# A change to a kernel

A Trainium2 kernel in Tile for eight cores. Each change is traced through the code before it is run; then its result is given, and at the end why.

## The inputs

From the reference program:

~~~python
kernel_name = 'mk_hybrid_d1_jaxref_r8_e00b52'
~~~

The reference program's inputs, by name, type and shape, before any split over the cores:

~~~text
L0_attn_a_x: bfloat16 [8, 512, 128]
L0_attn_a_w_qkv: bfloat16 [3072, 128]
L0_attn_a_w_fproj: bfloat16 [64, 32]
L0_attn_a_b_fproj: bfloat16 [64]
L0_attn_a_w_out: bfloat16 [128, 1024]
L0_attn_a_b_out: bfloat16 [128]
L0_attn_b_wq: bfloat16 [128, 128]
L0_attn_b_bq: bfloat16 [128]
L0_attn_b_wk: bfloat16 [128, 128]
L0_attn_b_bk: bfloat16 [128]
L0_attn_b_wv: bfloat16 [128, 128]
L0_attn_b_bv: bfloat16 [128]
L0_attn_b_wo: bfloat16 [128, 128]
L0_attn_b_bo: bfloat16 [128]
L0_ffn_w1: bfloat16 [512, 128]
L0_ffn_b1: bfloat16 [512]
L0_ffn_w2: bfloat16 [128, 512]
L0_ffn_b2: bfloat16 [128]
~~~

## The kernel

This version passes the check below. Parts that the changes do not touch are left out, as marked.

~~~python
import numpy as np
import ml_dtypes
from concourse import mybir
from concourse.libnrt import PhysicalAddress
from concourse.replica_groups import get_dma_mask_from_physical, logical_to_physical_core_id
BF = mybir.dt.bfloat16
F32 = mybir.dt.float32
ACT = mybir.ActivationFunctionType
ALU = mybir.AluOpType
AX = mybir.AxisListType
def input_shard_spec():
    return {"L0_attn_a_x": (("core_a", "core_b", "hbm"), None, None)}
C_ID, C_COS, C_SIN, C_FOUR, C_KM, C_VM, C_JM, C_M4, C_E0 = 0, 128, 640, 1152, 1664, 1728, 1856, 2112, 2116
C_VM2 = 2628
C_END = 2756
R_B1, R_BO, R_B2, R_BBO, R_BQ, R_BK, R_BV, R_END = 0, 512, 640, 768, 896, 1024, 1152, 1280
def _consts():
# ... lines 18 to 31 left out
    for p in range(128):
        for h in range(16):
            if p // 8 == h:
                c[p, C_KM + h * 4:C_KM + h * 4 + 4] = 1.0
    for h in range(16):
        for j in range(4):
            c[h * 4 + j, C_VM + h * 8:C_VM + h * 8 + 8] = 1.0
    for t in range(4):
        for h in range(16):
            for j in range(4):
                if j > t:
                    c[:, C_JM + t * 64 + h * 4 + j] = -1e30
    for h in range(16):
        for j in range(2):
            c[h * 2 + j, C_VM2 + h * 8:C_VM2 + h * 8 + 8] = 1.0
    c[0, C_E0:C_E0 + 512] = 1.0
    for p in range(128):
        c[p, C_M4 + (p // 8) % 4] = 1.0
    return c.astype(np.float32).astype(ml_dtypes.bfloat16)
def _routes(arm):
    first, node = arm.logical - arm.logical % 8, int(arm) // 128
    phys = [logical_to_physical_core_id(first + r, node) for r in range(8)]
# ... lines 54 to 70 stand in the diff
    g = lambda n: ins["L0_" + n]
    PE, V, S, G = nc.tensor, nc.vector, nc.scalar, nc.gpsimd
    EN = mybir.EngineType
    ctab = nc.inline_tensor(_consts())
    with tc.sbuf_pool(name="w", bufs=1) as wp, tc.sbuf_pool(name="rot", bufs=3) as rp, \
            tc.sbuf_pool(name="pt", bufs=2) as ptp, tc.sbuf_pool(name="sm", bufs=4) as sp, \
            tc.psum_pool(name="ps", bufs=2) as pp:
        tiles = {}
        def T(shape, dt, name):
            if name not in tiles:
                tiles[name] = wp.tile(shape, dt, name=name)
            return tiles[name]
        table = [None, None]
        def load_table(name):
            if table[1] is None:
                table[0] = S.preload_act_table_set(name).ins
            else:
                with tc.issue_after(table[1]):
                    table[0] = S.preload_act_table_set(name).ins
        def act(*a, **k):
            if table[0] is None:
                table[1] = S.activation(*a, **k).ins
            else:
                with tc.issue_after(table[0]):
                    table[1] = S.activation(*a, **k).ins
# ... lines 96 to 105 left out
        for i in range(2):
            nc.gpsimd.dma_start(out=wfT[32:33, i], in_=g("attn_a_b_fproj")[:].unsqueeze(0))
# ... lines 108 to 110 left out
        nc.sync.dma_start(out=c[:, C_KM:C_END], in_=ctab[:, C_KM:C_END])
        woaT = T([128, 8, 128], BF, "woaT")
        wbT = T([128, 4, 128], BF, "wbT")
# ... lines 114 to 117 left out
        for i, n in enumerate(("wq", "wk", "wv", "wo")):
            nc.sync.dma_start_transpose(out=wbT[:, i:i + 1], in_=g("attn_b_" + n)[:, :])
# ... lines 120 to 129 left out
        mean1 = T([128, 1], BF, "mean1")
        V.memset(mean1[:], 1.0 / 128)
        rz = T([128, R_END], BF, "rz")
        V.memset(rz[:], 0.0)
        va = T([128, 4, 16, 65], BF, "va")
        V.memset(va[:, :, :, 64:65], 1.0)
        vb = T([128, 4, 16, 9], BF, "vb")
        V.memset(vb[:, :, :, 8:9], 1.0)
        for n, o, w in (("ffn_b1", R_B1, 512), ("attn_a_b_out", R_BO, 128), ("ffn_b2", R_B2, 128), ("attn_b_bo", R_BBO, 128),
                        ("attn_b_bq", R_BQ, 128), ("attn_b_bk", R_BK, 128), ("attn_b_bv", R_BV, 128)):
            nc.sync.dma_start(out=rz[0:1, o:o + w], in_=g(n)[:].unsqueeze(0))
        e0 = c[:, C_E0:C_E0 + 512]
        ident = c[:, C_ID:C_ID + 128]
        cos, sin = c[:, C_COS:C_COS + 512], c[:, C_SIN:C_SIN + 512]
        def ps(tag, dt=F32):
            n = {"s": 2048, "p": 1024, "o": 1024}[tag] // (2 if dt == F32 else 1)
            return pp.tile([128, n], dt, name=tag, tag=tag)
        def stats(xt, cs):
            st = sp.tile([128, 4, 6], F32, name="st")
            for t in cs:
                V.bn_stats(out=st[:, t], in_=xt[:, t])
            return st
        def aggregate(st, cs):
            mv = sp.tile([128, 4, 2], F32, name="mv")
            for t in cs:
# ... lines 155 to 182 left out
        def copy(eng, o, i):
            if eng is S:
                S.copy(out=o, in_=i)
            else:
                eng.tensor_copy(out=o, in_=i)
# ... lines 188 to 192 left out
        rsum = T([128, 128], F32, "rsum")
        ri_all = rsum[:, 0:64].rearrange("p (h t e) -> p h t e", t=4, e=1)
        def warm(n, tag="s", cols=512):
            pz = ps(tag)
            for i in range(n):
                PE.matmul(pz[:, 0:cols], lhsT=zz[:, 0:128], rhs=zz[:, 0:cols], start=True, stop=True)
# ... lines 199 to 215 left out
        def proj(p, j, tag="p"):
# ... lines 217 to 219 left out
            pq = ps(tag)
# ... lines 221 to 233 left out
        def project(p, j):
            d = rope_tiles(p, ("qs", "rt")) if j == 0 else rope_t[p]
            pq = ps("p")
# ... lines 237 to 253 left out
        def scores(p, jt):
# ... lines 255 to 257 left out
            pss = ps("s")
# ... lines 259 to 262 left out
            act(pts[p][:, jt].rearrange("p a b -> p (a b)"), pss[:], ACT.Exp, scale=0.125)
        scaling = []
        def attend_finish(hh):
            pov = pos[hh][:, 0:260].rearrange("p (i e) -> p i e", e=65)
            V.reciprocal(out=ri_all[:, hh], in_=pov[:, :, 64:65])
            scaling.append((hh, pov))
        def attend_scale():
            for hh, pov in scaling:
                V.tensor_tensor(out=oa[:, hh // 2, :, 64 * (hh % 2):64 * (hh % 2) + 64], in0=pov[:, :, 0:64],
                                in1=ri_all[:, hh].to_broadcast([128, 4, 64]), op=ALU.mult)
            del scaling[:]
        def attend(p, h, its):
# ... lines 275 to 277 left out
            po = pos[hh]
            for it in its:
                for jt in range(4):
                    PE.matmul(po[:, it * 65:it * 65 + 65], lhsT=pts[p][:, jt, h, it * 128:(it + 1) * 128],
# ... lines 282 to 301 left out
        m4x = T([128, 4, 128], BF, "m4x")
        perm = T([128, 4, 96], BF, "perm")
        def late_mask():
            G.memset(perm[:].rearrange("p a b -> p (a b)"), 0.0)
            G.tensor_copy(out=perm[:, :, 32:64], in_=ident.rearrange("p (q s) -> p s q", s=4))
            G.tensor_copy(out=m4x[:], in_=c[:, C_M4:C_M4 + 4].unsqueeze(2).to_broadcast([128, 4, 128]))
        def late_w1():
            w1f = w1[:].rearrange("p a b -> p (a b)")
            V.tensor_reduce(out=al1[:], in_=w1[:], axis=AX.X, op=ALU.add, apply_absolute_value=True)
            V.tensor_scalar(out=al1[:], in0=al1[:], scalar1=1.0 / 128, scalar2=None, op0=ALU.mult)
            V.tensor_scalar(out=sa[:], in0=w1f, scalar1=0.0, scalar2=None, op0=ALU.is_gt)
            V.tensor_scalar(out=sb[:], in0=w1f, scalar1=0.0, scalar2=None, op0=ALU.is_lt)
            V.tensor_tensor(out=s1[:], in0=sa[:], in1=sb[:], op=ALU.subtract)
        def scale_w1():
            for b in range(4):
                V.tensor_scalar(out=s1[:, b * 128:(b + 1) * 128], in0=s1[:, b * 128:(b + 1) * 128],
                                scalar1=al1[:, b:b + 1], scalar2=None, op0=ALU.mult)
# ... lines 319 to 322 left out
        def late_w2():
            V.tensor_reduce(out=al2[:], in_=w2[:], axis=AX.X, op=ALU.add, apply_absolute_value=True)
            V.tensor_scalar(out=al2[:], in0=al2[:], scalar1=1.0 / 512, scalar2=None, op0=ALU.mult)
            V.tensor_scalar(out=sa[:], in0=w2[:], scalar1=0.0, scalar2=al2[:], op0=ALU.is_gt, op1=ALU.mult)
            V.tensor_scalar(out=sb[:], in0=w2[:], scalar1=0.0, scalar2=al2[:], op0=ALU.is_lt, op1=ALU.mult)
            V.tensor_tensor(out=s2[:], in0=sa[:], in1=sb[:], op=ALU.subtract)
        oT = T([128, 8, 4, 128], BF, "oT")
        def o_transposes(ps_, tag="p"):
            pw_ = ps(tag, BF)
            for i, p in enumerate(ps_):
                for t in range(4):
                    k = i * 4 + t
                    PE.transpose(pw_[:, k * 128:(k + 1) * 128], oa[:, p, t], ident)
# ... lines 336 to 339 left out
        def out_start():
            del yacc[:]
            for h in range(2):
                yacc.append(ps("p"))
                for i in range(2):
                    PE.matmul(yacc[h][:, i * 128:(i + 1) * 128], lhsT=e0[:, 0:128], rhs=rz[:, R_BO:R_BO + 128],
                              start=i == 0, stop=False, skip_group_check=True)
        def out_proj(p, ts=(0, 1, 2, 3)):
# ... lines 348 to 353 stand in the diff
                PE.matmul(pv[:, n * 512:(n + 1) * 512], lhsT=xT[:, t * 128:(t + 1) * 128],
                          rhs=wT[:, 2, 512 * n:512 * n + 512], start=True, stop=True)
            S.copy(out=va[:, t, :, 0:64], in_=pv[:].rearrange("p (h d) -> p h d", d=64))
        fill = {
# ... lines 358 to 364 stand in the diff
            22: [late_mask],
            23: [late_w1],
            24: [scale_w1, transpose_w1],
            25: [lambda: out_proj(2), late_w2],
            26: [transpose_w2, lambda: out_proj(3)],
            27: [lambda: G.memset(every[:].rearrange("p h r e -> p (h r e)").bitcast(F32), 0.0)],
            28: [lambda: None, lambda: o_transposed(4)],
            30: [lambda: None, lambda: o_transposed(6, 1)],
# ... lines 373 to 381 left out
        ALL = {EN.PE, EN.DVE, EN.Activation, EN.Pool}
        with tc.manual_schedule(engines=ALL | {EN.SP}):
            warm(6)
# ... lines 385 to 387 left out
            act(lv[:], mv[:, :, 1], ACT.Ln, bias=eps[:])
            act(rs[:], lv[:], ACT.Exp, scale=-0.5)
            pr = ps("o", BF)
            PE.transpose(pr[0:32, 0:64], wf[:], ident[0:64, 0:64])
            S.copy(out=wfT[0:32], in_=pr[0:32, 0:64].unsqueeze(1).to_broadcast([32, 2, 64]))
            apply(xn1, x, mv, rs, range(4))
            rotate_w(0, S)
            warm(3)
            pst = ps("o", BF)
            for t in range(4):
                PE.transpose(pst[:, t * 128:(t + 1) * 128], xn1[:, t], ident)
# ... lines 399 to 401 left out
            S.copy(out=fT[:], in_=pf[:])
            rotate_w(1, G)
# ... lines 404 to 411 left out
            for i in range(32):
# ... lines 413 to 420 left out
                elif p == 7 and j < 2:
                    attend(6, j, (0, 1, 2, 3))
                elif p == 7:
                    attend_scale()
                    attend_by_key(7, j - 2)
                for f in todo:
                    f()
            attend_by_key(7, 2)
            out_proj(4)
            out_proj(5)
            attend_by_key(7, 3)
            for h in range(2):
                ts = slice(2 * h, 2 * h + 2)
# ... lines 434 to 451 stand in the diff
        x3b = T([128, 4, 128], BF, "x3b")
        y = T([64, 2, 512], BF, "y")
        hT = T([128, 4, 512], BF, "hT")
        def half_of(a, h):
# ... lines 456 to 472 stand in the diff
                PE.matmul(py[:, i * 128:(i + 1) * 128], lhsT=e0[:, 0:128], rhs=rz[:, R_B2:R_B2 + 128], start=i == 0, stop=False, skip_group_check=True)
            return py
        def down(py, h, b):
            for i in range(2):
                t = 2 * h + i
                PE.matmul(py[:, i * 128:(i + 1) * 128], lhsT=hT[:, b, t * 128:(t + 1) * 128], rhs=w2T[:, b * 128:(b + 1) * 128],
                          start=False, stop=b == 3, skip_group_check=True)
        def down_end(py, h):
            V.tensor_tensor(out=half_of(x2, h), in0=py[:, 0:256], in1=half_of(x1, h), op=ALU.add)
        def final_start(h):
            py = ps("o")
            for st in range(4):
                o = py[0:64, st * 128:(st + 1) * 128]
                PE.matmul(o, lhsT=e0[:, 0:64], rhs=rz[:, R_B2:R_B2 + 128], start=st == 0, stop=False, skip_group_check=True)
                for i in range(2):
                    PE.matmul(o, lhsT=perm[:, st, 32 - 32 * i:96 - 32 * i], rhs=x3b[:, 2 * h + i], start=False, stop=False, skip_group_check=True)
            return py
        def final(nT, h):
            ffn_up(nT, h, (0, 1, 2, 3))
            py = final_start(h)
            for b in range(4):
                final_down(py, h, b)
            V.tensor_copy(out=y[:, h, 0:256], in_=py[0:64, 0:256])
            S.copy(out=y[:, h, 256:512], in_=py[0:64, 256:512])
        def final_down(py, h, b):
            for st in range(4):
                PE.matmul(py[0:64, st * 128:(st + 1) * 128], lhsT=hT[:, b, 256 * h + st:256 * h + 256:4], rhs=w2T[:, b * 128:(b + 1) * 128],
                          start=False, stop=b == 3, skip_group_check=True)
        SC = 1.0 / float(np.sqrt(8.0))
        kT = T([128, 512], BF, "kT")
# ... lines 503 to 518 stand in the diff
            for i in range(8):
                r = slice(32 * (gg * 2 + i // 4), 32 * (gg * 2 + i // 4) + 32)
                PE.matmul(pss[:, i * 128:(i + 1) * 128], lhsT=qx[r, i % 4, cs], rhs=kT[r, cs], start=True, stop=True)
            ms = sp.tile([128, 8, 1], F32, name="ms")
            psv = pss[:].rearrange("p (h s) -> p h s", s=128)
            V.tensor_reduce(out=ms[:, :, 0], in_=psv, axis=AX.X, op=ALU.max)
            sf = sp.tile([128, 8, 128], F32, name="sf")
            V.tensor_tensor(out=sf[:], in0=psv, in1=ms[:].to_broadcast([128, 8, 128]), op=ALU.subtract)
            pe = sp.tile([128, 8, 128], BF, name="pe")
            act(pe[:], sf[:], ACT.Exp, scale=SC)
            pw_ = ps("o", BF)
            for i in range(8):
                PE.transpose(pw_[:, i * 128:(i + 1) * 128], pe[:, i], ident)
            V.tensor_copy(out=pbs[:, ch, gg * 8:gg * 8 + 8].rearrange("p h t -> p (h t)"), in_=pw_[:])
        okc = T([128, 128], F32, "okc")
        okb = T([128, 128], BF, "okb")
        cnt = T([1, 1], F32, "cnt")
        bad = T([1, 1], mybir.dt.int32, "bad")
        def check(cs):
            V.tensor_scalar(out=okc[:, cs], in0=rsum[:, cs], scalar1=1e-20, scalar2=1e20, op0=ALU.max, op1=ALU.min)
            V.tensor_tensor(out=okb[:, cs], in0=okc[:, cs], in1=rsum[:, cs], op=ALU.is_equal)
        xmb = T([128, 4], BF, "xmb")
        inter = [{n: T(shape, dt, n + str(h)) for n, shape, dt in (
            ("km", [128, 2 * h + 2], BF), ("kmx", [128, 16, 2 * h + 2], BF), ("xm16", [128, 16, 2 * h + 2], BF),
# ... lines 543 to 642 stand in the diff
                xc, xn, xT_ = (T([128, 4, 128], BF, n + "c"), T([128, 4, 128], BF, n + "n"), T([128, 512], BF, n + "T"))
                r2 = rs[:, cs[0]:cs[-1] + 1]
                m = len(cs)
                def bn():
                    for t in cs:
                        V.bn_stats(out=st[:, t], in_=xt[:, t])
                def ag():
                    for t in cs:
                        V.bn_aggr(out=mv[:, t], in_=st[:, t])
                def ce():
                    for t in cs:
                        V.tensor_scalar(out=xc[:, t], in0=xt[:, t], scalar1=mv[:, t, 0:1], scalar2=None, op0=ALU.subtract)
                def sl():
                    for t in cs:
                        V.tensor_scalar(out=xn[:, t], in0=xc[:, t], scalar1=rs[:, t:t + 1], scalar2=None, op0=ALU.mult)
                def tr():
                    tl[k] = ps("o", BF)
                    for i, t in enumerate(cs):
                        PE.transpose(tl[k][:, i * 128:(i + 1) * 128], xn[:, t], ident)
                add("bn" + k, "DVE", 202 * m, deps, bn)
                add("ag" + k, "DVE", 127 * m - 52, ["bn" + k], ag)
                add("ep" + k, "DVE", 70, ["ag" + k], lambda: V.tensor_scalar(
                    out=r2, in0=mv[:, cs[0]:cs[-1] + 1, 1], scalar1=1e-5, scalar2=None, op0=ALU.add))
                add("pw" + k, "Pool", 345 + 160 * m, ["ep" + k], lambda: G.tensor_tensor(out=r2, in0=r2, in1=half[:, 0:m], op=ALU.pow))
                add("ce" + k, "DVE", 196 * m, ["ag" + k], ce)
                add("sl" + k, "DVE", 163 * m, ["pw" + k, "ce" + k], sl)
                add("tr" + k, "PE", 107 * m, ["sl" + k], tr, alloc="o")
                cp("ct" + k, "tr" + k, 128 * m, xT_[:, 128 * cs[0]:128 * cs[-1] + 128], lambda: tl[k][:, 0:128 * m], True)
                return "ct" + k
            def ups(w, nT, h, deps, gelu_dep):
                cols = slice(256 * h, 256 * h + 256)
                for b in range(4):
                    k, tag = "%s%d%d" % (w, h, b), "sp"[b % 2]
                    def up(b=b, k=k, tag=tag):
                        tl[k] = ps(tag)
# ... lines 678 to 697 stand in the diff
                for b in range(4):
                    add("dn%d%d" % (h, b), "PE", 214, ["gef%d%d" % (h, b), "ds%d" % h], lambda h=h, b=b: down(tl["d%d" % h], h, b))
                add("x2%d" % h, "DVE", 335, ["dn%d%d" % (h, b) for b in range(4)], lambda h=h: down_end(tl["d%d" % h], h), frees=["ds%d" % h])
            add("chA", "DVE", 364, ["x10"], lambda: check(slice(0, 64)))
            add("exp", "ACT", 1283, ["gef1%d" % b for b in range(4)], lambda: load_table("natural_log_exp_and_others"))
            bT = T([128, 512], BF, "bT")
            for h in range(2):
                hs = str(h)
# ... lines 706 to 733 stand in the diff
                cp("cm" + hs, "m" + hs, 2, xmb[:, 2 * h:2 * h + 2], lambda h=h: tl["m%d" % h][:, 0:2])
                for t in (2 * h, 2 * h + 1):
                    for gg in range(2):
                        k = "%d%d" % (t, gg)
                        if exact:
                            add("e" + k, "PE", 1, ["ck" + hs, "mk%d" % t, "exp"], lambda t=t, gg=gg: exact_scores_b(t, gg))
                            continue
# ... lines 741 to 752 stand in the diff
                d, J, hs, ms = inter[h], 2 * h + 2, str(h), ["cm%d" % i for i in range(h + 1)]
# ... lines 754 to 760 stand in the diff
                        t = 2 * h + i
                        mask = c[:, C_JM + 64 * t:C_JM + 64 * t + 64].rearrange("p (h j) -> p h j", j=4)[:, :, 0:J]
                        biased(tl["is%d" % h][:, i * 16 * J:(i + 1) * 16 * J], qT[:, t * 128:(t + 1) * 128], d["kmx"][:].rearrange("p h j -> p (h j)"), e0[:, 0:128], mask)
                def psi(h=h, J=J):
# ... lines 765 to 779 stand in the diff
                add("is" + hs, "PE", 260, ["kx" + hs, "cq" + hs], isc, alloc="p")
                add("mx" + hs, "DVE", w, ["is" + hs], lambda d=d, psi=psi: V.tensor_reduce(out=d["mx"][:, :, 0], in_=psi(), axis=AX.X, op=ALU.max))
                add("si" + hs, "DVE", w, ["mx" + hs], lambda d=d, psi=psi, J=J: V.tensor_tensor(
                    out=d["si"][:], in0=psi(), in1=d["mx"][:].to_broadcast([128, 32, J]), op=ALU.subtract), frees=["is" + hs])
                add("ie" + hs, "ACT", 150 + 50 * h, ["si" + hs, "exp"], lambda h=h: inter_exp(h))
                add("su" + hs, "DVE", w, ["ie" + hs], lambda d=d: V.tensor_reduce(out=d["su"][:, :, 0], in_=d["si"][:], axis=AX.X, op=ALU.add))
                add("rc" + hs, "DVE", 269, ["su" + hs], lambda d=d: V.reciprocal(out=d["su"][:], in_=d["su"][:]))
                add("ai" + hs, "DVE", w, ["rc" + hs], lambda d=d, J=J: V.tensor_tensor(
# ... lines 788 to 794 stand in the diff
                lambda: load_table("gelu_apprx_tanh_and_others"))
            for t in range(4):
                ts, h = str(t), t // 2
                rb = rsum[:, 64 + 16 * t:80 + 16 * t].unsqueeze(2)
                def pov(t=t):
                    return tl["in%d" % t][:, 0:144].rearrange("p (h e) -> p h e", e=9)
                def inp(t=t):
                    tl["in%d" % t] = ps("o")
                    for hd in range(16):
                        PE.matmul(tl["in%d" % t][:, hd * 9:hd * 9 + 9], lhsT=pbs[:, t, hd], rhs=vb[:, t, hd], start=True, stop=True)
                def bop(t=t, d=inter[h]):
                    tl["bo%d" % t] = ps("p")
                    o = tl["bo%d" % t][:, 0:128]
                    PE.matmul(o, lhsT=ob[:, t].rearrange("p h d -> p (h d)"), rhs=ident, start=True, stop=False)
                    PE.matmul(o, lhsT=d["vmx"][:], rhs=d["aT"][:, (t % 2) * 128:(t % 2) * 128 + 128], start=False, stop=True)
                def rbp(t=t):
                    tl["rb%d" % t] = ps("o")
                    biased(tl["rb%d" % t][:, 0:128], obT[:, t], wbT[:, 3], e0[:, 0:128], rz[:, R_BBO:R_BBO + 128])
                add("in" + ts, "PE", 540, ["e%d0" % t, "e%d1" % t, "cv%d" % h], inp, alloc="o")
                add("ir" + ts, "DVE", 165, ["in" + ts], lambda pov=pov, rb=rb: V.reciprocal(out=rb, in_=pov()[:, :, 8:9]))
# ... lines 815 to 821 stand in the diff
            add("chB", "DVE", 364, ["ir%d" % t for t in range(4)], lambda: check(slice(64, 128)))
            def cntp():
                tl["cnt"] = ps("p")
                PE.matmul(tl["cnt"][0:1, 0:128], lhsT=ones[:], rhs=okb[:], start=True, stop=True)
            add("cnt", "PE", 107, ["chA", "chB"], cntp, alloc="p")
            add("ccnt", "DVE", 198, ["cnt"], lambda: V.tensor_reduce(out=cnt[:], in_=tl["cnt"][0:1, 0:128], axis=AX.X, op=ALU.add), frees=["cnt"])
            add("bad", "DVE", 69, ["ccnt"], lambda: V.tensor_scalar(out=bad[:], in0=cnt[:], scalar1=float(128 * 128), scalar2=None, op0=ALU.is_lt))
            gT = T([128, 512], BF, "gT")
            g0 = ln("g", x3, (0, 1), ["x30", "x31"], "0")
            g1 = [ln("g", x3, (t,), ["x3%d" % t], str(t)) for t in (2, 3)]
            def fs(h):
                tl["y%d" % h] = final_start(h)
            add("fs0", "PE", 1200, ["x3b0", "x3b1"], lambda: fs(0), alloc="o")
            ups("g", gT, 0, [g0], ["gelu2"])
            for b in range(4):
                add("fd%d" % b, "PE", 428, ["geg0%d" % b, "fs0"], lambda b=b: final_down(tl["y0"], 0, b))
            add("yv", "DVE", 331, ["fd%d" % b for b in range(4)], lambda: V.tensor_copy(out=y[:, 0, 0:256], in_=tl["y0"][0:64, 0:256]), frees=["fs0"])
            add("ya", "ACT", 264, ["fd%d" % b for b in range(4)], lambda: S.copy(out=y[:, 0, 256:512], in_=tl["y0"][0:64, 256:512]), frees=["fs0"])
            for n in list(tasks) if exact else ORDER:
                if n in tasks:
                    tasks[n]()
                else:
                    warm(int(n[2:]), n[1], 128)
# ... lines 845 to 847 left out
        flag = nc.values_load(bad[0:1, 0:1], engines=(EN.PE, EN.DVE, EN.Activation, EN.Pool, EN.SP), min_val=0, max_val=1)
# ... lines 849 to 861 left out
        with tc.collective(replica_groups=[list(range(8))], shared_outs=[every[:]], sems=2) as cc:
# ... lines 863 to 867 left out
            with fast.Else():
                table[1] = None
                load_table("natural_log_exp_and_others")
                queue[0] = S
                for p in range(8):
# ... lines 873 to 882 left out
                    for h in range(2):
                        r = slice(h * 64, h * 64 + 64)
                        for it in range(4):
                            pss = ps("s")
                            PE.matmul(pss[:, 0:512], lhsT=qk[r, 0, it * 128:(it + 1) * 128], rhs=qk[r, 1], start=True, stop=True)
                            ms = sp.tile([128, 1], F32, name="ma")
                            V.tensor_reduce(out=ms[:], in_=pss[:, 0:512], axis=AX.X, op=ALU.max)
                            V.tensor_scalar(out=ms[:], in0=ms[:], scalar1=-0.125, scalar2=None, op0=ALU.mult)
                            pe = sp.tile([128, 4, 128], BF, name="pa")
                            act(pe[:].rearrange("p a b -> p (a b)"), pss[:, 0:512], ACT.Exp, scale=0.125, bias=ms[:])
                            pw_ = ps("p", BF)
                            for jt in range(4):
                                PE.transpose(pw_[:, jt * 128:(jt + 1) * 128], pe[:, jt], ident)
# ... lines 896 to 900 left out
                out_start()
# ... lines 902 to 911 left out
~~~

## The check

Each version is built for the chip and then run in the instruction-level simulator with its race detector on. The run must end, and the outputs must be finite and agree with the reference within bounds. A version can fail by a data race, a semaphore race, a deadlock, NaN or inf, wrong values, a read of memory that it has not written, or a refusal by the build. The simulator fills memory that was never written with NaN and refuses most reads of bytes that still belong to an earlier tile. Tile gives a tile its slot at its first write; tiles of one tag take their slots in the order in which the code first writes them, while other ready work may be reordered; a deadlock over slots is found when the kernel is built.

## Change 1, to the kernel above

~~~diff
--- before.py
+++ after.py
@@ -54,17 +54,17 @@
     masks = {r: get_dma_mask_from_physical(phys[r], phys[0]) for r in range(1, 8)}
     return PhysicalAddress.from_phys(phys[0], node_id=node), masks
 ORDER = """
-gelu1 x10 bnu0 agu0 epu0 ceu0 pwu0 x11 wo23 b1 slu0 bnu1 wp3 tru0 ctu0 agu1 wp4 upf02 upf03 epu1 upf00 cb1 ceu1 pwu1
-upf01 gef02 ds0 chA gef01 wo2 dn02 slu1 gef00 dn01 gef03 tru1 dn00 ctu1 dn03 upf11 upf13 x20 upf10 gef11 upf12 ds1
-bnb0 gef10 dn11 gef12 agb0 dn10 gef13 epb0 dn12 ceb0 pwb0 exp dn13 x21 slb0 bnb1 wp10 trb0 m0 ctb0 cm0 agb1 wp4 q0 xm0
-epb1 k0 ceb1 pwb1 cq0 km0 vm0 ck0 ckm0 mk1 v0 late slb1 s11 cv0 vx0 mk0 s10 e11 m1 trb1 kx0 cm1 is0 ctb1 xm1 km1 e10
-mx0 s00 si0 ckm1 k1 kx1 q1 e00 ck1 s01 cq1 in1 mk2 ie0 e01 is1 mk3 s21 su0 ir1 v1 e21 im1 s20 mx1 rc0 in0 ai0 cv1 si1
-at0 s30 ir0 ie1 cat0 e20 su1 bo1 vm1 im0 cbo1 bo0 vx1 rb1 cbo0 rc1 s31 e30 ai1 rb0 x31 at1 x30 in2 x3b1 e31 x3b0 bng0
-fs0 ir2 im2 cat1 agg0 in3 gelu2 epg0 ceg0 pwg0 bo2 ir3 im3 chB wp6 bo3 cbo2 slg0 cbo3 wo2 cnt rb2 ccnt x32 bad ws5 rb3
-x3b2 bng2 agg2 x33 epg2 wp6 trg0 ceg2 pwg2 bng3 ctg0 agg3 x3b3 epg3 wp6 upg01 slg2 pwg3 upg00 ceg3 trg2 geg01 upg02
-upg03 ctg2 geg00 slg3 trg3 fd1 geg03 ctg3 fd0 geg02 fd3 fd2 yv ya
+gelu1 x10 bnu0 agu0 epu0 ceu0 pwu0 x11 slu0 bnu1 wo29 tru0 ctu0 agu1 wp4 upf00 upf01 epu1 upf02 gef00 ceu1 pwu1 ds0
+upf03 gef02 chA dn00 gef01 slu1 dn02 gef03 tru1 dn01 ctu1 dn03 upf12 x20 upf10 upf11 gef12 upf13 ds1 bnb0 gef11 dn12
+gef10 agb0 dn11 gef13 epb0 ceb0 pwb0 dn10 exp dn13 slb0 x21 wp7 trb0 ctb0 m0 bnb1 cm0 wp3 q0 xm0 v0 agb1 km0 cq0 k0
+epb1 ceb1 pwb1 ck0 mk1 ckm0 late kx0 ws10 s11 slb1 is0 cv0 trb1 e11 s10 ctb1 vm0 mx0 v1 vx0 e10 si0 m1 mk0 q1 cq1 ws4
+s00 ie0 cm1 cv1 s01 su0 xm1 mk2 e00 k1 km1 rc0 in1 ck1 e01 ai0 s21 ckm1 kx1 ir1 is1 vm1 im1 at0 e21 mx1 s20 si1 in0
+vx1 mk3 ie1 ir0 cat0 wp2 s31 su1 e20 im0 bo1 rc1 bo0 cbo1 cbo0 wo3 rb1 e31 ai1 rb0 x31 s30 x30 x3b1 at1 in2 x3b0 bng0
+e30 fs0 cat1 ir2 agg0 im2 gelu2 ceg0 in3 epg0 bo2 pwg0 ir3 im3 cbo2 chB wp6 bo3 rb2 slg0 cbo3 cnt x32 ccnt ws4 rb3
+x3b2 bng2 x33 agg2 wp4 trg0 x3b3 epg2 bad bng3 pwg2 ctg0 ceg2 agg3 wp6 upg02 epg3 upg01 slg2 pwg3 upg03 geg02 ceg3
+trg2 upg00 ctg2 geg03 fd2 slg3 geg00 trg3 fd3 ctg3 geg01 fd0 fd1 yv ya
 """.split()
-ON_ACT = """cat1 cbo0 cbo2 cbo3 ck0 cm0 cq0 ctg0 cv0 cv1""".split()
+ON_ACT = """cat0 cbo2 cbo3 ck0 ckm0 cm0 cm1 cq0 ctb0 ctg0 cv1""".split()
 def kernel(tc, ins, outs):
     nc = tc.nc
     out = outs[0]
@@ -348,6 +348,12 @@
             for t in ts:
                 PE.matmul(yacc[t // 2][:, (t % 2) * 128:(t % 2) * 128 + 128], lhsT=oT[:, p, t], rhs=woaT[:, p],
                           start=False, stop=p == 7, skip_group_check=True)
+        bc = T([128, 8], F32, "bias_cols")
+        def bias_columns():
+            pb = ps("p")
+            for i, o in enumerate((R_B1, R_B1 + 128, R_B1 + 256, R_B1 + 384, R_BQ, R_BK, R_BV, R_BV)):
+                PE.matmul(pb[:, min(i, 6):min(i, 6) + 1], lhsT=rz[:, o:o + 128], rhs=c[:, C_E0:C_E0 + 1], start=i < 7, stop=i != 6)
+            V.tensor_copy(out=bc[:, 0:7], in_=pb[:, 0:7])
         def vproj(t):
             pv = ps("s")
             for n in range(2):
@@ -358,7 +364,7 @@
             0: [lambda: vproj(2), lambda: rotate_w(2, G)],
             1: [lambda: vproj(3)],
             13: [lambda: o_transposed(0)],
-            18: [out_start],
+            18: [bias_columns, out_start],
             19: [lambda: out_proj(0)],
             20: [lambda: out_proj(1)],
             21: [lambda: o_transposed(2)],
@@ -434,18 +440,16 @@
                 for hh, pov in scaling:
                     V.tensor_tensor(out=oa[:, 7, ts, 64 * (hh % 2):64 * (hh % 2) + 64], in0=pov[:, ts, 0:64],
                                     in1=ri_all[:, hh, ts].to_broadcast([128, 2, 64]), op=ALU.mult)
-            warm(7, "s", 256)
+            warm(5, "s", 256)
             del scaling[:]
             for h in range(2):
                 pw_ = ps("s", BF)
                 for i in range(2):
                     PE.transpose(pw_[:, i * 128:(i + 1) * 128], oa[:, 7, 2 * h + i], ident)
                 S.copy(out=oT[:, 7, 2 * h:2 * h + 2].rearrange("p t b -> p (t b)"), in_=pw_[:, 0:256])
-            warm(3, "s", 256)
             out_proj(6)
             for h in range(2):
                 out_proj(7, (2 * h, 2 * h + 1))
-        b1c = T([128, 4], F32, "b1c")
         x1 = T([128, 4, 128], F32, "x1")
         x2 = T([128, 4, 128], F32, "x2")
         x3 = T([128, 4, 128], F32, "x3")
@@ -456,17 +460,12 @@
             return a[:, 2 * h:2 * h + 2].rearrange("p t e -> p (t e)")
         def residual_a(h):
             V.tensor_tensor(out=half_of(x1, h), in0=yacc[h][:, 0:256], in1=half_of(x, h), op=ALU.add)
-        def bias_columns():
-            pb = ps("p")
-            for b in range(4):
-                PE.matmul(pb[:, b:b + 1], lhsT=rz[:, R_B1 + b * 128:R_B1 + (b + 1) * 128], rhs=e0[:, 0:1], start=True, stop=True)
-            V.tensor_copy(out=b1c[:], in_=pb[:, 0:4])
         def ffn_up(nT, h, bs):
             cols = slice(256 * h, 256 * h + 256)
             for b in bs:
                 ph = ps("s" if b % 2 else "p")
                 PE.matmul(ph[:, 0:256], lhsT=w1T[:, b * 128:(b + 1) * 128], rhs=nT[:, cols], start=True, stop=True)
-                act(hT[:, b, cols], ph[:, 0:256], ACT.Gelu_apprx_tanh, bias=b1c[:, b:b + 1])
+                act(hT[:, b, cols], ph[:, 0:256], ACT.Gelu_apprx_tanh, bias=bc[:, b:b + 1])
         def down_start():
             py = ps("o")
             for i in range(2):
@@ -503,16 +502,11 @@
         qT = T([128, 512], BF, "qT")
         qx = T([128, 4, 512], BF, "qx")
         pbs = T([128, 4, 16, 128], BF, "pbs")
+        def mm(o, lhsT, rhs, start=True, stop=True):
+            PE.matmul(o, lhsT=lhsT, rhs=rhs, start=start, stop=stop)
         def biased(o, lhsT, rhs, lb, rb):
-            PE.matmul(o, lhsT=lhsT, rhs=rhs, start=True, stop=False)
-            PE.matmul(o, lhsT=lb, rhs=rb, start=False, stop=True)
-        def scores_b(ch, gg):
-            cs = slice(ch * 128, (ch + 1) * 128)
-            pss = ps("s")
-            for i in range(2):
-                r = slice(32 * (gg * 2 + i), 32 * (gg * 2 + i) + 32)
-                PE.matmul(pss[:, i * 512:(i + 1) * 512], lhsT=kT[r, cs], rhs=qx[r, :, cs], start=True, stop=True)
-            act(pbs[:, ch, gg * 8:gg * 8 + 8].rearrange("p h t -> p (h t)"), pss[:], ACT.Exp, scale=SC)
+            mm(o, lhsT, rhs, stop=False)
+            mm(o, lb, rb, start=False)
         def exact_scores_b(ch, gg):
             cs = slice(ch * 128, (ch + 1) * 128)
             pss = ps("s")
@@ -543,100 +537,32 @@
             ("vmx", [32 * h + 32, 128], BF), ("si", [128, 32, 2 * h + 2], F32), ("mx", [128, 32, 1], F32), ("su", [128, 32, 1], F32),
             ("ai", [128, 2, 32 * h + 32], BF), ("aT", [32 * h + 32, 256], BF))} for h in range(2)]
         ob = T([128, 4, 16, 8], BF, "ob")
-        def q_b(bT, h):
-            cols = slice(256 * h, 256 * h + 256)
-            pq = ps("p")
-            biased(pq[:, 0:256], wbT[:, 0], bT[:, cols], rz[:, R_BQ:R_BQ + 128], e0[:, 0:256])
-            return pq
-        def k_b(bT, h, eng):
-            cols = slice(256 * h, 256 * h + 256)
-            pk = ps("p")
-            biased(pk[:, 0:256], wbT[:, 1], bT[:, cols], rz[:, R_BK:R_BK + 128], e0[:, 0:256])
-            copy(eng, kT[:, cols], pk[:, 0:256])
-        def mask_q(ch, src):
-            V.tensor_tensor(out=qx[:, :, 128 * ch:128 * ch + 128], in0=src.unsqueeze(1).to_broadcast([128, 4, 128]), in1=m4x[:], op=ALU.mult)
-        def means_b(h):
-            bn = T([128, 4, 128], BF, "bn")
-            pv = ps("o")
-            for i in range(2):
-                PE.matmul(pv[:, i:1 + i], lhsT=bn[:, 2 * h + i], rhs=mean1[:], start=True, stop=True)
-            V.tensor_copy(out=xmb[:, 2 * h:2 * h + 2], in_=pv[:, 0:2])
-        def values_b(bT, h):
-            pv = ps("o")
-            for i in range(2):
-                t = 2 * h + i
-                biased(pv[:, i * 128:(i + 1) * 128], bT[:, t * 128:(t + 1) * 128], wbT[:, 2], e0[:, 0:128], rz[:, R_BV:R_BV + 128])
-            V.tensor_copy(out=vb[:, 2 * h:2 * h + 2, :, 0:8], in_=pv[:, 0:256].rearrange("p (t h d) -> p t h d", h=16, d=8))
-        def inter_means(h):
-            d, J = inter[h], 2 * h + 2
-            pm = ps("o")
-            biased(pm[:, 0:J], wbT[:, 1], xmb[:, 0:J], rz[:, R_BK:R_BK + 128], e0[:, 0:J])
-            G.tensor_copy(out=d["xm16"][:], in_=xmb[:, 0:J].unsqueeze(1).to_broadcast([128, 16, J]))
-            V.tensor_copy(out=d["km"][:], in_=pm[:, 0:J])
-            V.tensor_tensor(out=d["kmx"][:], in0=c[:, C_KM:C_KM + 64].rearrange("p (h j) -> p h j", j=4)[:, :, 0:J],
-                            in1=d["km"][:].unsqueeze(1).to_broadcast([128, 16, J]), op=ALU.mult)
-        def inter_scores(h):
-            d, J = inter[h], 2 * h + 2
-            pi = ps("p")
-            for i in range(2):
-                t = 2 * h + i
-                o = pi[:, i * 16 * J:(i + 1) * 16 * J]
-                mask = c[:, C_JM + 64 * t:C_JM + 64 * t + 64].rearrange("p (h j) -> p h j", j=4)[:, :, 0:J]
-                biased(o, qT[:, t * 128:(t + 1) * 128], d["kmx"][:].rearrange("p h j -> p (h j)"), e0[:, 0:128], mask)
-            psi = pi[:, 0:32 * J].rearrange("p (a j) -> p a j", j=J)
-            V.tensor_reduce(out=d["mx"][:, :, 0], in_=psi, axis=AX.X, op=ALU.max)
-            V.tensor_tensor(out=d["si"][:], in0=psi, in1=d["mx"][:].to_broadcast([128, 32, J]), op=ALU.subtract)
-        def inter_values(h):
-            d, J = inter[h], 2 * h + 2
-            pm2 = ps("o")
-            biased(pm2[0:16 * J, 0:128], d["xm16"][:].rearrange("p h j -> p (h j)"), wbT[:, 2], e0[:, 0:16 * J], rz[:, R_BV:R_BV + 128])
-            cm = C_VM if h else C_VM2
-            V.tensor_tensor(out=d["vmx"][:], in0=pm2[0:16 * J, 0:128], in1=c[0:16 * J, cm:cm + 128], op=ALU.mult)
+        def mask_q(ch, src, bias=None):
+            o, i0 = qx[:, :, 128 * ch:128 * ch + 128], src.unsqueeze(1).to_broadcast([128, 4, 128])
+            if bias is None:
+                V.tensor_tensor(out=o, in0=i0, in1=m4x[:], op=ALU.mult)
+            else:
+                V.scalar_tensor_tensor(out=o, in0=i0, scalar=bias, in1=m4x[:], op0=ALU.add, op1=ALU.mult)
         def inter_exp(h):
             sif = inter[h]["si"][:].rearrange("p a j -> p (a j)")
             act(sif, sif, ACT.Exp, scale=SC)
-        def inter_weights(h):
-            d, J = inter[h], 2 * h + 2
-            V.tensor_reduce(out=d["su"][:, :, 0], in_=d["si"][:], axis=AX.X, op=ALU.add)
-            V.reciprocal(out=d["su"][:], in_=d["su"][:])
-            V.tensor_tensor(out=d["ai"][:].rearrange("p t (h j) -> p (t h) j", j=J), in0=d["si"][:],
-                            in1=d["su"][:].to_broadcast([128, 32, J]), op=ALU.mult)
-        def inter_transpose(h, eng):
-            d, J = inter[h], 2 * h + 2
-            pa = ps("p", BF)
-            for i in range(2):
-                PE.transpose(pa[0:16 * J, i * 128:(i + 1) * 128], d["ai"][:, i], ident)
-            copy(eng, d["aT"][:], pa[0:16 * J, 0:256])
-        def intra(t):
-            po = ps("o")
-            for h in range(16):
-                PE.matmul(po[:, h * 9:h * 9 + 9], lhsT=pbs[:, t, h], rhs=vb[:, t, h], start=True, stop=True)
-            pov = po[:, 0:144].rearrange("p (h e) -> p h e", e=9)
-            rb = rsum[:, 64 + 16 * t:80 + 16 * t].unsqueeze(2)
-            V.reciprocal(out=rb, in_=pov[:, :, 8:9])
-            V.tensor_tensor(out=ob[:, t], in0=pov[:, :, 0:8], in1=rb.to_broadcast([128, 16, 8]), op=ALU.mult)
         obT = T([128, 4, 128], BF, "obT")
-        def both(t, eng):
-            pt_ = ps("p")
-            PE.matmul(pt_[:, 0:128], lhsT=ob[:, t].rearrange("p h d -> p (h d)"), rhs=ident, start=True, stop=False)
-            d = inter[t // 2]
-            PE.matmul(pt_[:, 0:128], lhsT=d["vmx"][:], rhs=d["aT"][:, (t % 2) * 128:(t % 2) * 128 + 128], start=False, stop=True)
-            copy(eng, obT[:, t], pt_[:, 0:128])
-        def residual_b(t):
-            py = ps("o")
-            biased(py[:, 0:128], obT[:, t], wbT[:, 3], e0[:, 0:128], rz[:, R_BBO:R_BBO + 128])
-            V.tensor_tensor(out=x3[:, t], in0=py[:, 0:128], in1=x2[:, t], op=ALU.add)
-            G.tensor_copy(out=x3b[:, t], in_=x3[:, t])
         def middle(exact):
             tasks = {}
             tl = {}
             def add(name, eng, dur, deps, fn, alloc=None, frees=()):
                 tasks[name] = fn
-            def cp(name, dep, n, out, in_, two=False):
+            def cp(name, dep, n, out, in_, two=False, bias=None):
                 on_act = name in ON_ACT
-                dur = 51 + 0.833 * n if on_act else 65 + (0.52 if two else 1.04) * n
-                add(name, "ACT" if on_act else "DVE", dur, [dep], lambda: copy(S if on_act else V, out, in_()), frees=[dep])
-            sc = exact_scores_b if exact else None
+                dur = 51 + 93 * (bias is not None) + 0.833 * n if on_act else 65 + (0.52 if two else 1.04) * n
+                def fn():
+                    if bias is None:
+                        copy(S if on_act else V, out, in_())
+                    elif on_act:
+                        S.activation(out, in_(), ACT.Identity, bias=bias)
+                    else:
+                        V.tensor_scalar(out=out, in0=in_(), scalar1=bias, scalar2=None, op0=ALU.add)
+                add(name, "ACT" if on_act else "DVE", dur, [dep], fn, frees=[dep])
             def ln(n, xt, cs, deps, tag):
                 k = n + tag
                 st, mv, rs = sp.tile([128, 4, 6], F32, name="st"), sp.tile([128, 4, 2], F32, name="mv"), sp.tile([128, 4], F32, name="rs")
@@ -678,20 +604,14 @@
                         PE.matmul(tl[k][:, 0:256], lhsT=w1T[:, b * 128:(b + 1) * 128], rhs=nT[:, cols], start=True, stop=True)
                     add("up" + k, "PE", 213, deps, up, alloc=tag)
                     add("ge" + k, "ACT", 358, ["up" + k] + gelu_dep, lambda b=b, k=k: act(
-                        hT[:, b, cols], tl[k][:, 0:256], ACT.Gelu_apprx_tanh, bias=b1c[:, b:b + 1]), frees=["up" + k])
+                        hT[:, b, cols], tl[k][:, 0:256], ACT.Gelu_apprx_tanh, bias=bc[:, b:b + 1]), frees=["up" + k])
             add("gelu1", "ACT", 1283, [], lambda: load_table("gelu_apprx_tanh_and_others"))
             for h in range(2):
                 add("x1%d" % h, "DVE", 335, [] if h == 0 else ["x10"], lambda h=h: residual_a(h))
             uT = T([128, 512], BF, "uT")
-            def b1_start():
-                tl["b1"] = ps("p")
-                for b in range(4):
-                    PE.matmul(tl["b1"][:, b:b + 1], lhsT=rz[:, R_B1 + b * 128:R_B1 + (b + 1) * 128], rhs=e0[:, 0:1], start=True, stop=True)
-            add("b1", "PE", 150, ["x11"], b1_start, alloc="p")
-            cp("cb1", "b1", 4, b1c[:], lambda: tl["b1"][:, 0:4])
             for h in range(2):
                 u = ln("u", x1, (2 * h, 2 * h + 1), ["x1%d" % h], str(h))
-                ups("f", uT, h, [u], ["gelu1", "cb1"])
+                ups("f", uT, h, [u], ["gelu1"])
                 def ds(h=h):
                     tl["d%d" % h] = down_start()
                 add("ds%d" % h, "PE", 214, [u], ds, alloc="o")
@@ -706,28 +626,28 @@
                 bt = ln("b", x2, (2 * h, 2 * h + 1), ["x2" + hs], hs)
                 def kp(h=h):
                     tl["k%d" % h] = ps("p")
-                    biased(tl["k%d" % h][:, 0:256], wbT[:, 1], bT[:, 256 * h:256 * h + 256], rz[:, R_BK:R_BK + 128], e0[:, 0:256])
+                    mm(tl["k%d" % h][:, 0:256], wbT[:, 1], bT[:, 256 * h:256 * h + 256])
                 def qp(h=h):
                     tl["q%d" % h] = ps("p")
-                    biased(tl["q%d" % h][:, 0:256], wbT[:, 0], bT[:, 256 * h:256 * h + 256], rz[:, R_BQ:R_BQ + 128], e0[:, 0:256])
+                    mm(tl["q%d" % h][:, 0:256], wbT[:, 0], bT[:, 256 * h:256 * h + 256])
                 def vp(h=h):
                     tl["v%d" % h] = ps("o")
                     for i in range(2):
                         t = 2 * h + i
-                        biased(tl["v%d" % h][:, i * 128:(i + 1) * 128], bT[:, t * 128:(t + 1) * 128], wbT[:, 2], e0[:, 0:128], rz[:, R_BV:R_BV + 128])
+                        mm(tl["v%d" % h][:, i * 128:(i + 1) * 128], bT[:, t * 128:(t + 1) * 128], wbT[:, 2])
                 def mp(h=h):
                     tl["m%d" % h] = ps("o")
                     for i in range(2):
                         PE.matmul(tl["m%d" % h][:, i:1 + i], lhsT=T([128, 4, 128], BF, "bn")[:, 2 * h + i], rhs=mean1[:], start=True, stop=True)
-                add("k" + hs, "PE", 426, [bt], kp, alloc="p")
-                add("q" + hs, "PE", 426, [bt], qp, alloc="p")
-                cp("ck" + hs, "k" + hs, 256, kT[:, 256 * h:256 * h + 256], lambda h=h: tl["k%d" % h][:, 0:256])
+                add("k" + hs, "PE", 213, [bt], kp, alloc="p")
+                add("q" + hs, "PE", 213, [bt], qp, alloc="p")
+                cp("ck" + hs, "k" + hs, 256, kT[:, 256 * h:256 * h + 256], lambda h=h: tl["k%d" % h][:, 0:256], bias=bc[:, 5:6])
                 if h == 0:
-                    add("mk0", "DVE", 602, ["q0"], lambda: mask_q(0, tl["q0"][:, 0:128]), frees=["q0"])
-                cp("cq" + hs, "q" + hs, 256, qT[:, 256 * h:256 * h + 256], lambda h=h: tl["q%d" % h][:, 0:256])
+                    add("mk0", "DVE", 602, ["q0"], lambda: mask_q(0, tl["q0"][:, 0:128], bc[:, 4:5]), frees=["q0"])
+                cp("cq" + hs, "q" + hs, 256, qT[:, 256 * h:256 * h + 256], lambda h=h: tl["q%d" % h][:, 0:256], bias=bc[:, 4:5])
                 for t in (1,) if h == 0 else (2, 3):
                     add("mk%d" % t, "DVE", 335, ["cq" + hs], lambda t=t: mask_q(t, qT[:, t * 128:(t + 1) * 128]))
-                add("v" + hs, "PE", 428, [bt], vp, alloc="o")
+                add("v" + hs, "PE", 214, [bt], vp, alloc="o")
                 cp("cv" + hs, "v" + hs, 256, vb[:, 2 * h:2 * h + 2, :, 0:8],
                    lambda h=h: tl["v%d" % h][:, 0:256].rearrange("p (t h d) -> p t h d", h=16, d=8))
                 add("m" + hs, "PE", 120, ["slb" + hs], mp, alloc="o")
@@ -741,12 +661,13 @@
                         def sb_(t=t, gg=gg, k=k):
                             tl["s" + k] = ps("s")
                             cs = slice(t * 128, (t + 1) * 128)
-                            for i in range(2):
-                                r = slice(32 * (gg * 2 + i), 32 * (gg * 2 + i) + 32)
-                                PE.matmul(tl["s" + k][:, i * 512:(i + 1) * 512], lhsT=kT[r, cs], rhs=qx[r, :, cs], start=True, stop=True)
+                            for i in range(4):
+                                r = slice(32 * i, 32 * i + 32)
+                                PE.matmul(tl["s" + k][:, i * 256:(i + 1) * 256], lhsT=kT[r, cs], rhs=qx[r, 2 * gg:2 * gg + 2, cs], start=True, stop=True)
                         add("s" + k, "PE", 430, ["ck" + hs, "mk%d" % t], sb_, alloc="s")
                         add("e" + k, "ACT", 904, ["s" + k, "exp"], lambda t=t, gg=gg, k=k: act(
-                            pbs[:, t, gg * 8:gg * 8 + 8].rearrange("p h t -> p (h t)"), tl["s" + k][:], ACT.Exp, scale=SC), frees=["s" + k])
+                            pbs[:, t].rearrange("p (i m) t -> p i m t", m=4)[:, :, 2 * gg:2 * gg + 2],
+                            tl["s" + k][:].rearrange("p (i m t) -> p i m t", i=4, m=2), ACT.Exp, scale=SC), frees=["s" + k])
             if not exact:
                 add("late", "Pool", 30, ["pwb1"], lambda: G.memset(every[:, 1, 7, 511:512], 0.0))
             for h in range(2):
@@ -754,7 +675,7 @@
                 w = 132 + 70 * h
                 def kmp(h=h, J=J):
                     tl["km%d" % h] = ps("o")
-                    biased(tl["km%d" % h][:, 0:J], wbT[:, 1], xmb[:, 0:J], rz[:, R_BK:R_BK + 128], e0[:, 0:J])
+                    mm(tl["km%d" % h][:, 0:J], wbT[:, 1], xmb[:, 0:J])
                 def isc(h=h, J=J, d=d):
                     tl["is%d" % h] = ps("p")
                     for i in range(2):
@@ -765,15 +686,15 @@
                     return tl["is%d" % h][:, 0:32 * J].rearrange("p (a j) -> p a j", j=J)
                 def vmp(h=h, J=J, d=d):
                     tl["vm%d" % h] = ps("o")
-                    biased(tl["vm%d" % h][0:16 * J, 0:128], d["xm16"][:].rearrange("p h j -> p (h j)"), wbT[:, 2], e0[:, 0:16 * J], rz[:, R_BV:R_BV + 128])
+                    mm(tl["vm%d" % h][0:16 * J, 0:128], d["xm16"][:].rearrange("p h j -> p (h j)"), wbT[:, 2])
                 def atp(h=h, J=J, d=d):
                     tl["at%d" % h] = ps("p", BF)
                     for i in range(2):
                         PE.transpose(tl["at%d" % h][0:16 * J, i * 128:(i + 1) * 128], d["ai"][:, i], ident)
                 cmask = C_VM if h else C_VM2
-                add("km" + hs, "PE", 120, ms, kmp, alloc="o")
+                add("km" + hs, "PE", 60, ms, kmp, alloc="o")
                 add("xm" + hs, "Pool", 170, ms, lambda d=d, J=J: G.tensor_copy(out=d["xm16"][:], in_=xmb[:, 0:J].unsqueeze(1).to_broadcast([128, 16, J])))
-                cp("ckm" + hs, "km" + hs, J, d["km"][:], lambda h=h, J=J: tl["km%d" % h][:, 0:J])
+                cp("ckm" + hs, "km" + hs, J, d["km"][:], lambda h=h, J=J: tl["km%d" % h][:, 0:J], bias=bc[:, 5:6])
                 add("kx" + hs, "DVE", 100, ["ckm" + hs], lambda d=d, J=J: V.tensor_tensor(
                     out=d["kmx"][:], in0=c[:, C_KM:C_KM + 64].rearrange("p (h j) -> p h j", j=4)[:, :, 0:J],
                     in1=d["km"][:].unsqueeze(1).to_broadcast([128, 16, J]), op=ALU.mult))
@@ -788,7 +709,7 @@
                     out=d["ai"][:].rearrange("p t (h j) -> p (t h) j", j=J), in0=d["si"][:], in1=d["su"][:].to_broadcast([128, 32, J]), op=ALU.mult))
                 add("at" + hs, "PE", 214, ["ai" + hs], atp, alloc="p")
                 cp("cat" + hs, "at" + hs, 256, d["aT"][:], lambda h=h, J=J: tl["at%d" % h][0:16 * J, 0:256], True)
-                add("vm" + hs, "PE", 260, ["xm" + hs], vmp, alloc="o")
+                add("vm" + hs, "PE", 130, ["xm" + hs], vmp, alloc="o")
                 add("vx" + hs, "DVE", 202, ["vm" + hs], lambda d=d, J=J, h=h, cmask=cmask: V.tensor_tensor(
                     out=d["vmx"][:], in0=tl["vm%d" % h][0:16 * J, 0:128], in1=c[0:16 * J, cmask:cmask + 128], op=ALU.mult), frees=["vm" + hs])
             add("gelu2", "ACT", 1283, ["e%d%d" % (t, gg) for t in range(4) for gg in range(2)] + ["ie0", "ie1"],
@@ -815,7 +736,7 @@
                 add("im" + ts, "DVE", 202, ["ir" + ts], lambda pov=pov, rb=rb, t=t: V.tensor_tensor(
                     out=ob[:, t], in0=pov()[:, :, 0:8], in1=rb.to_broadcast([128, 16, 8]), op=ALU.mult), frees=["in" + ts])
                 add("bo" + ts, "PE", 214, ["im" + ts, "vx%d" % h, "cat%d" % h], bop, alloc="p")
-                cp("cbo" + ts, "bo" + ts, 128, obT[:, t], lambda t=t: tl["bo%d" % t][:, 0:128])
+                cp("cbo" + ts, "bo" + ts, 128, obT[:, t], lambda t=t: tl["bo%d" % t][:, 0:128], bias=bc[:, 6:7])
                 add("rb" + ts, "PE", 214, ["cbo" + ts], rbp, alloc="o")
                 add("x3" + ts, "DVE", 202, ["rb" + ts], lambda t=t: V.tensor_tensor(out=x3[:, t], in0=tl["rb%d" % t][:, 0:128], in1=x2[:, t], op=ALU.add), frees=["rb" + ts])
                 add("x3b" + ts, "Pool", 230, ["x3" + ts], lambda t=t: G.tensor_copy(out=x3b[:, t], in_=x3[:, t]))
~~~

### Trace

1. Hunks in order.
 - `ORDER` and `ON_ACT` are rewritten; `b1` and `cb1` leave.
 - `bias_columns` moves up, writes seven columns of `bc` [128, 8] through a `p` tile, and runs in fill 18 before `out_start`.
 - One warm is shortened and one removed.
 - `b1c` becomes `bc`.
 - `mm` is added and unused eager helpers go.
 - `mask_q` and `cp` gain a bias.
 - K, Q, V, km and vm projections lose their bias matmul.
 - `sb_` now runs four 32-row matmuls into a two-bank `s` tile, with a new `pbs` view.
 - `cbo` adds `bc[:, 6:7]`.

2. `bias_columns`, by index. i=0..3 write columns 0..3 from R_B1, +128, +256, +384. i=4 gives bq, i=5 bk. i=6 goes to column 6 with `start=True, stop=False`. i=7 goes to `min(7,6)`=6 with `start=False, stop=True`. Do later starts spoil columns 0..5? The Trainium skill's PSUM page says first_mm clears bits over the bank but leaves data, and those columns are finished. At i=7 column 6's bit is set by i=6, so it adds: column 6 = 2·bv. rhs `c[:, C_E0:C_E0+1]` is 1 only on row 0, and the bias sits in row 0 of `rz`. Column 7 is neither written nor read.

3. Why 2·bv? `ob` is a softmax average of unbiased v (normalised through the ones column of `vb`), and `aT`·`vmx` is another average with weights summing to one per head. Each used to carry bv once, so the sum carried it twice. `cbo` puts channels on partitions, matching the column. The algebra holds.

4. q and k. `kT`, `qT` and `km` have channels on partitions, and `ck`, `cq`, `ckm` add columns 5, 4 and 5. `mk0` computes (q0 + bc4)·m4x with one PSUM tensor, one SBUF tensor and a [P,1] fp32 scalar: legal for the Vector engine. `mk1` to `mk3` read `qT`, already biased. The mask term of `isc` still uses `biased`.

5. The ACT copies with bias call `S.activation(... ACT.Identity ...)` outside `act`. Could a table be missing? Identity is a cheap filler present in every set, by the skill's ScalarE page, so either table serves.

6. Slots at fill 18: `pb` takes one `p` bank and ends with the V copy; `out_start` then takes two. The PE's wait for `pb` depends only on that copy, which needs only earlier matmuls. No cycle shows. Lines 358 to 364 show nothing between them.

7. The first trips of `ORDER`. `x10` and `x11` free the `p` pair. upf00 (s), upf01 (p), upf02 (s), then gef00, ds0 (o), upf03 (p). upf12 comes after gef00 and gef02. ds1 comes after x20 and ctu1. Each finds a slot.

8. Middle trip: q0 and k0 hold both `p` slots. ck0 frees k0's. is0 is written before mk0, and q0 is held until mk0. Does is0 wait for q0? mx0 precedes mk0 on DVE, so a strict rotation would lock. But slots come from a free set: in the same order `fs0` keeps one `o` slot until `yv` and `ya` while in3, rb2, rb3 and trg0 pass through the other, and the passing order had that too. is0 takes k0's slot, si0 frees it, and q1 follows mk0.

9. Rest: v0 and km0 share `o`; cv0 and ckm0 precede trb1 and vm0. vm0 and v1 are live together, vx0 frees one before m1. km1 and in1, then vm1 after ckm1; in0 after im1. k1, is1, at0 in `p`: ck1 precedes is1. rb1 and rb0, then in2 after x31, fs0 after x30, in3 after im2. s tiles: s11/s10, s00/s01, s21/s20, s31/s30, each after the matching e. Dependencies such as s00 after mk0, in1 after cv0 and gelu2 after e30 and ie1 hold. No deadlock.

10. Head layout: head = 4·i + m, with i the 32-row group and m the `qx` index. New `sb_` puts heads i, m=2gg..2gg+1 at columns i·256. The e task writes `pbs[:, t]` viewed (i m), m in 2gg:2gg+2, from (i m t) with m=2. For gg=1, i=3: heads 14 and 15 at columns 768..1023. Both e tasks precede `in`. Values fit.

11. The banks of `sb_`. `tl["s"+k]` has 1024 fp32 columns: bank A is 0..511, bank B 512..1023.
 - i=0: rows 0:32, columns 0:256, bank A.
 - i=1: rows 32:64, columns 256:512, bank A.
 - i=2: rows 64:96, bank B.
 - i=3: rows 96:128, bank B.

 Before, gg=0 sent rows 0:32 to bank A (512 columns) and rows 32:64 to bank B: one row tile per bank. `exact_scores_b` keeps the same split: i=0..3 use one row group in bank A, i=4..7 the next in bank B.

12. Does anything order i=0 and i=1? Both have K=32, start in different row groups and write all 128 output partitions, so all quadrants of bank A are shared. The skill's PSUM page says different row tiles must not access one bank at the same time and that software must synchronise them; such writes raise the collision at four or more columns, and here there are 256. The TensorE page says matmuls in distinct row groups run concurrently, starting about 4 ns apart; completion in issue order does not separate the overlapping writes. Between two TensorE instructions Tile leaves only queue order, which does not cover row tiles. The disjoint columns do not help. i=2 and i=3 repeat this in bank B. It happens first at s11, then in all eight s tasks, since `mm` and `PE.matmul` add no wait.

13. Other small-K matmuls: `vmx` in `bop` (K=32 for h=0) accumulates after a K=128 matmul in the same place, as before. `bias_columns` is K=128 throughout. Nothing else new there.

14. Weighing. Arithmetic, slots and operand legality close. The open fault is step 12: in the main path, two row tiles write one bank × quadrant with nothing between them, on every schedule. The forecast is a PSUM bank conflict reported as a race at the first score task; the doubt left is whether the detector models row-tile overlap.

Verdict before the run: it fails with a data race (chance of passing: 27 in 100).

### Result

The version failed with a data race.

~~~text
concourse.bass_interp.WorkerRaceCondition: Worker process crashed during simulation: 1 (exit code 1), 2 (exit code 1), 3 (exit code 1), 4 (exit code 1), 5 (exit code 1), 6 (exit code 1), 7 (exit code 1), 8 (exit code 1)
Worker 1 raised bass_rust.PsumBankConflict: PSUM bank conflict (core 0): PE WRITE(s_1179) and the earlier PE WRITE(s_1179) both use PSUM bank 0, partitions 0-31, and nothing orders them: the earlier instruction is PE instruction #1026 and engine PE is only synchronized with PE instructions through #1004. PSUM collision: two Tensor Engine matmuls from different row tiles (stationary operands at SBUF partitions 0 and 32, tiling mode 32x128) write the same PSUM bank quadrant (partitions 0-127 and 0-127) without ordering. The PE array runs different row tiles of one tiling mode concurrently; on tr [cut]
Prior Instruction I-1180 :  PE Matmult wait:S[DVE_88]>=152 out=[dt.float32@s_1179_set:[[1024, 128], [1, 256]]] in=[dt.bfloat16@qx_938_set+1152:[[2048, 32], [512, 2], [1, 128]], dt.bfloat16@kT_936_set+128:[[512, 32], [1, 128]]] start_tensor_calc=True stop_tensor_calc=True tile_size=(32, 128) tile_position=(0, 0) ldweights=False  layer=timed_kernel
Current Instruction I-1181 :  PE Matmult out=[dt.float32@s_1179_set+256:[[1024, 128], [1, 256]]] in=[dt.bfloat16@qx_938_set+66688:[[2048, 32], [512, 2], [1, 128]], dt.bfloat16@kT_936_set+16512:[[512, 32], [1, 128]]] start_tensor_calc=True stop_tensor_calc=True tile_size=(32, 128) tile_position=(32, 0) ldweights=False  layer=timed_kernel
Prior Instruction Traceback:
File "kernel.py", line 768, in kernel
nT = middle(False)
File "kernel.py", line 763, in middle
tasks[n]()
File "kernel.py", line 666, in sb_
PE.matmul(tl["s" + k][:, i * 256:(i + 1) * 256], lhsT=kT[r, cs], rhs=qx[r, 2 * gg:2 * gg + 2, cs], start=True, st
~~~

## Trying a fix

Steps 11 and 12 found it: I-1180 and I-1181 are `s11` with i=0 and i=1, tile_position (0, 0) and (32, 0), both in bank 0 of s_1179. The message is cut after "on tr". Two banks hold two row tiles, so each `sb_` must use two.

~~~diff
--- before.py
+++ after.py
@@ -662,11 +662,10 @@
                             tl["s" + k] = ps("s")
                             cs = slice(t * 128, (t + 1) * 128)
-                            for i in range(4):
-                                r = slice(32 * i, 32 * i + 32)
-                                PE.matmul(tl["s" + k][:, i * 256:(i + 1) * 256], lhsT=kT[r, cs], rhs=qx[r, 2 * gg:2 * gg + 2, cs], start=True, stop=True)
+                            for i in range(2):
+                                r = slice(32 * (gg * 2 + i), 32 * (gg * 2 + i) + 32)
+                                PE.matmul(tl["s" + k][:, i * 512:(i + 1) * 512], lhsT=kT[r, cs], rhs=qx[r, :, cs], start=True, stop=True)
                         add("s" + k, "PE", 430, ["ck" + hs, "mk%d" % t], sb_, alloc="s")
                         add("e" + k, "ACT", 904, ["s" + k, "exp"], lambda t=t, gg=gg, k=k: act(
-                            pbs[:, t].rearrange("p (i m) t -> p i m t", m=4)[:, :, 2 * gg:2 * gg + 2],
-                            tl["s" + k][:].rearrange("p (i m t) -> p i m t", i=4, m=2), ACT.Exp, scale=SC), frees=["s" + k])
+                            pbs[:, t, gg * 8:gg * 8 + 8].rearrange("p h t -> p (h t)"), tl["s" + k][:], ACT.Exp, scale=SC), frees=["s" + k])
             if not exact:
                 add("late", "Pool", 30, ["pwb1"], lambda: G.memset(every[:, 1, 7, 511:512], 0.0))
~~~

Each score task again gives one 32-row tile a whole bank of 512 columns, and its exp writes heads 8·gg to 8·gg+7, so the layout of `pbs` still agrees with `inp`. A reused `s` slot waits for the exp that read it. The slot counts and `ORDER` stay, and the build already accepted them. The risk is a later fault that the first one hid: the new bias sums, the Identity copies, or the new order beside the remote writes. Chance of passing: 85 in 100.

The patched version passed the check.

The pass confirms that one row tile per bank of an `s` tile removes the conflict, and that the bias columns, `cbo` and the new `ORDER` hold beside it; the patched version was not run on a chip. The patch cures the fault and adds no wait. It gives up the four-row-group split in `sb_` and its `pbs` view. "must use two" is too strong: a wait between the two writes of a bank would also order them.

## Why change 1 failed

The deciding rule is in the Trainium skill's PSUM page: different row tiles may not write one bank × quadrant at the same time, and software must order them. Queue order is not enough there. Before the change, `i * 512:(i + 1) * 512` gave each of the two row tiles a bank of its own. A chip would be harmed too: that page reports error 1004 at four or more fp32 columns, and here there are 256.

The trace in hindsight. The forecast before the first run was right. Steps 11 and 12 decided it: the column-to-bank split, then the lack of anything but queue order between row tiles. The `qx` offset 1152 = 2·512 + 128 gives gg=1, t=1, so the first task hit is `s11`, as step 12 says. The offsets of the second matmul recount to i=1 of that task: 66688 = 32·2048 + 1152 and 16512 = 32·512 + 128.

The result settles the doubt in step 14, since the detector does model row-tile overlap. It also settles the slot question of steps 6 to 9, because a deadlock over slots is found when the kernel is built, and this version was built and ran. Step 8 had inferred the free set from the passing order, and the build bears that out. The patched version supports the algebra of steps 2 to 4: it keeps the bias columns, the projections without their bias matmul and the bias in `cbo`, and its values agree with the reference. What step 6 says of lines 358 to 364 can be read in the diff, which prints all seven; the attention loop that runs them is only partly shown.

To carry over. When a change regroups small-K matmuls whose operands start at different 32-partition groups, list for each one its row tile, its tiling mode and its output bank, and check that no bank × quadrant gets two row tiles of one tiling mode without a wait or an explicit drain; disjoint columns and issue order do not protect it.
